# A change to a kernel

A Trainium2 kernel in raw Bass. Each change is traced through the code before it is run; then its result is given, and at the end why.

## The inputs

From the reference program:

~~~python
kernel_name = 'mk_adj_resnorm_d4_adj_r2_87b3a1'
~~~

The reference program's inputs, by name, type and shape:

~~~text
x: float32 [64, 128, 512]
adj: float32 [128, 128]
L0_gnn_bias: float32 [128]
L1_gnn_bias: float32 [512]
L2_gnn_W_lang: float32 [512, 512]
L2_gnn_W_grav: float32 [512, 512]
L2_gnn_W_V: float32 [512, 512]
L2_gnn_W_O: float32 [512, 512]
L2_gnn_gate_logit: float32 []
L2_gnn_log_sigma: float32 []
L3_gnn_bias: float32 [128]
~~~

## The kernel

This version passes the check below. Parts that the changes do not touch are left out, as marked.

~~~python
import concourse.bass as bass
from concourse import mybir
from contextlib import ExitStack, contextmanager
F32 = mybir.dt.float32
F16 = mybir.dt.float16
BF16 = mybir.dt.bfloat16
ALU = mybir.AluOpType
ACT = mybir.ActivationFunctionType
AX_X = mybir.AxisListType.X
ABSMAX = bass.bass_isa.ReduceOp.absmax
RMAX = bass.bass_isa.ReduceOp.max
B, P, N = 64, 128, 512
C = N // P
RUN, BAND = 16, 32
G = 4
NG = B // G
LATE = 2
# ... lines 18 to 25 left out
S_COL = 2.0 ** 15
S_W = 2.0 ** 13
S_AN = 2.0 ** 15
S_SQ = 2.0 ** 6
# ... lines 30 to 35 left out
 NSQ_MAX, SX, SAN, F_B, TMP_A, TMP_B, HALF, TMP_C, PLUS_HALF) = range(25)
NSCAL = 25
def need(eng, sem, value):
    if isinstance(value, int) and value <= 0:
        return
    eng.wait_ge(sem, value)
@contextmanager
def strided(eng, start, end, step):
    with eng.Fori(start // step, end // step) as u:
        yield u * step
def settle(eng, sem, value, idle):
    if isinstance(value, int):
        return need(eng, sem, value)
    eng.wait_ge(sem, value)
    eng.sem_inc(idle, 1)
class Step:
    def __init__(self, i, rem, total):
        self.i, self.rem, self.total = i, rem, total
# ... lines 54 to 59 left out
def pipeline(eng, total, depth, ring, step, ahead=0, special=0):
    head = -(-max(depth + ring, special) // ring) * ring
# ... lines 62 to 77 left out
class Chip:
    def __init__(self, nc, ctx):
        self.nc, self.ctx = nc, ctx
        self.n = 0
        self.taken = []
        self.X = self.sb(ctx, "x_all", [P, B, N])
        self.ident = self.sb(ctx, "ident", [P, P])
        self.ones = self.sb(ctx, "ones", [P, P])
        self.adj = self.sb(ctx, "adj", [P, P])
# ... lines 87 to 89 left out
        self.idle = {e: nc.alloc_semaphore(name=f"idle_{e}") for e in ("sp", "dve", "pool", "act")}
        self.rn_rows = nc.dram_tensor("rn_rows", (B, N), F32, kind="Internal").ap()
    def sb(self, ctx, name, shape, dt=F32):
        self.n += 1
        return ctx.enter_context(self.nc.sbuf_tensor(f"{name}_{self.n}", shape, dt))
    def ps(self, ctx, name, shape=(P, N), dt=F32):
        self.n += 1
        return ctx.enter_context(self.nc.psum_tensor(f"{name}_{self.n}", list(shape), dt))
    def sem(self, name):
        self.n += 1
        self.taken.append(self.nc.alloc_semaphore(name=f"{name}_{self.n}"))
        return self.taken[-1]
    def release_semaphores(self):
        self.nc.clear_and_free_semaphores(self.taken)
        self.taken = []
        self.nc.all_engine_barrier()
    def s(self, k):
        return self.sc[:, k:k + 1]
class Chain:
    def __init__(self, eng, sem):
        self.eng, self.sem, self.n = eng, sem, 0
    def __call__(self, ins):
        self.n += 1
        ins.then_inc(self.sem, 1)
        self.eng.wait_ge(self.sem, self.n)
def upper(d):
    return slice(d * P, N)
class ColumnScales:
    def __init__(self, k, rows_bank, scale, layer, early, tiles):
        self.k, self.scale = k, scale
# ... lines 120 to 131 left out
        self.chain, self.clamped, self.root_r, self.ready, self.stored, self.top = (k.sem(n) for n in (
            "rn_chain", "clamped", "root_ready", "rn_ready", "rn_stored", "nsq_top"))
    def clamp(self, dve):
        k = self.k
        k.nc.vector.tensor_scalar(self.d, self.src, 1.0 / self.scale, 1e-24, ALU.mult, ALU.max).then_inc(self.clamped, 1)
        dve.wait_ge(self.clamped, 1)
        k.nc.vector.tensor_reduce(k.sc[self.rows, NSQ_MAX:NSQ_MAX + 1], self.d, axis=AX_X, op=ALU.max).then_inc(self.top, 1)
    def take_root(self, act):
        act.wait_ge(self.clamped, 1)
        self.k.nc.scalar.activation(self.root, self.d, ACT.Sqrt).then_inc(self.root_r, 1)
    def invert(self, dve):
        dve.wait_ge(self.root_r, 1)
        self.k.nc.vector.reciprocal(self.rn, self.root).then_inc(self.chain, 1)
    def refine(self, dve):
        nc, d, root, rn = self.k.nc, self.d, self.root, self.rn
        dve.wait_ge(self.chain, 1)
        nc.vector.tensor_tensor(root, rn, rn, ALU.mult).then_inc(self.chain, 1)
        dve.wait_ge(self.chain, 2)
        nc.vector.scalar_tensor_tensor(root, d, -0.5 * S_RN, root, ALU.mult, ALU.mult).then_inc(self.chain, 1)
        dve.wait_ge(self.chain, 3)
        nc.vector.scalar_tensor_tensor(rn, root, 1.5 * S_RN, rn, ALU.add, ALU.mult).then_inc(self.ready, 1)
    def store(self, queue):
        queue.wait_ge(self.ready, 1)
        for rows, at in self.runs:
            queue.dma_start(self.k.rn_rows[at], rows).then_inc(self.stored, 16)
    def all_stored(self, eng):
        eng.wait_ge(self.stored, 16 * len(self.runs))
# ... lines 159 to 162 left out
class Operand:
    def __init__(self, k, mix, n, name, regions, sum_col):
        self.k, self.name, self.regions, self.sum_col = k, name, regions, sum_col
        self.scale_col, self.inverse_col = {"wl": (W_WL, M_WL), "wg": (W_WG, M_WG), "m": (W_M, M_M)}[name]
        self.hi, self.lo = mix.w[f"{name}_h"], mix.w[f"{name}_l"]
        self.part, self.q, self.half = mix.part[:, n, :], mix.fro[:, n:n + 1], mix.half[:, n:n + 1]
        self.prod, self.sq, self.sum, self.q_in, self.chain, self.scale_r, self.tmp_r, self.hi_r, self.lo_r = (
            k.sem(f"{name}_{n}") for n in ("product", "squares", "square_sum", "norm_in", "scale_chain", "scale_ready",
                                           "scaled", "hi", "lo"))
# ... lines 172 to 194 left out
        self.k.nc.scalar.activation(self.q, self.sum_col, ACT.Copy, scale=1.0 / (S_F * S_F)).then_inc(self.q_in, 1)
    def scales(self, pool):
# ... lines 197 to 205 left out
        scale = self.k.s(self.scale_col)
# ... lines 207 to 212 left out
    def scale_and_hi_on_vector(self, dve, buf):
        nc = self.k.nc
        dve.wait_ge(self.scale_r, 1)
        for d in range(C):
            for cs, src, scale in self.scaled_pieces(d):
                last = nc.vector.tensor_scalar(buf[:, d, cs], src, scale, None, ALU.mult)
            last.then_inc(self.tmp_r, 1)
        for d in range(C):
            dve.wait_ge(self.tmp_r, d + 1)
            nc.vector.tensor_copy(self.at(self.hi, d, self.cols(d)), buf[:, d, self.cols(d)]).then_inc(self.hi_r, 1)
    def lo_part(self, pool, buf):
        for d in range(C):
            pool.wait_ge(self.hi_r, d + 1)
            pool.tensor_tensor(self.at(self.lo, d, self.cols(d)), buf[:, d, self.cols(d)], self.at(self.hi, d, self.cols(d)),
                               ALU.subtract).then_inc(self.lo_r, 1)
# ... lines 228 to 233 left out
    def lo_direct(self, dve):
        for d in range(C):
            dve.wait_ge(self.hi_r, d + 1 if self.name == "m" else C)
            for cs, src, scale in self.scaled_pieces(d):
                self.k.nc.vector.scalar_tensor_tensor(self.at(self.lo, d, cs), src, scale, self.at(self.hi, d, cs), ALU.mult,
                                                      ALU.subtract).then_inc(self.lo_r, 1)
def packed(banks):
    return [banks[0][:, 0:N], banks[1][:, 0:N - P], banks[2][:, 0:N - 2 * P], banks[1][:, N - P:N]], banks[2][:, N - 1:N]
class MixWeights:
    def __init__(self, k, ctx, w, wl, wg, wv, wo):
        self.k, self.w = k, w
        self.a, self.b = (k.sb(ctx, n, [P, C, N]) for n in ("weights_a", "weights_b"))
        self.sources = {"wl": wl, "wg": wg, "wv": wv, "wo": wo}
        self.win = {}
        self.part = k.sb(ctx, "part_sq", [P, 3, C])
# ... lines 249 to 254 stand in the diff
        for h, half in enumerate(halves):
            sp.dma_start(half.rearrange("p (c n) -> p c n", c=C // 2),
                         self.sources["wv"][h * 2 * P:(h + 1) * 2 * P].rearrange("(c p) n -> p c n", p=P)
# ... lines 258 to 285 stand in the diff
                column = lambda t: t.rearrange("(p o) -> p o", o=1)
                single = lambda t: t.rearrange("(a b) -> a b", a=1).broadcast_to([P, 1])
                for q in range(PARTS):
                    sp.dma_start(k.X[:, per * q:per * (q + 1), :],
                                 x[per * q:per * (q + 1)].rearrange("b l n -> l b n")).then_inc(x_in[q], 16)
                    if q == 1:
                        mix.load(sp, "wl", mix.a)
                    if q == 0:
                        sp.dma_start(k.adj[:], adj).then_inc(small_in, 16)
                        sp.dma_start(k.bias0[:], column(b0)).then_inc(small_in, 16)
                        sp.dma_start(k.bias3[:], column(b3)).then_inc(small_in, 16)
                        sp.dma_start(k.s(GATE), single(gate)).then_inc(small_in, 16)
                        sp.dma_start(k.s(SIG), single(logsig)).then_inc(small_in, 16)
# ... lines 299 to 304 stand in the diff
                pool.wait_ge(zeroed, 1)
                pool.memset(unit_col[:, RUN - 1:RUN], 1.0).then_inc(consts, 1)
                pool.memset(k.ones[:], 1.0).then_inc(consts, 1)
# ... lines 308 to 310 left out
                pool.wait_ge(zeroed, 2)
                pool.affine_select(out=k.ident[:], in_=k.ident[:], compare_op=ALU.not_equal, fill=1.0, base=0,
                                   pattern=[[-1, P]], channel_multiplier=1).then_inc(consts, 1)
# ... lines 314 to 321 stand in the diff
                nc.scalar.activation(k.s(SIG), k.s(SIG), ACT.Exp, scale=-2.0)
                nc.scalar.activation(k.s(GATE), k.s(GATE), ACT.Exp, scale=-1.0)
                for q in range(PARTS):
                    if q == 6:
# ... lines 326 to 338 stand in the diff
                for b in range(B):
                    half, i = b // (2 * RUN), b % (2 * RUN) // 2
# ... lines 341 to 347 stand in the diff
                    if b == 7:
                        pe.wait_ge(mix.win["wl"], 16)
                    if b in (7, 11, 15, 19):
# ... lines 351 to 356 stand in the diff
                dve.wait_ge(small_in, 80)
                nc.vector.tensor_reduce(k.s(M_ADJ), k.adj[:], axis=AX_X, op=ALU.max,
                                        apply_absolute_value=True).then_inc(mx, 1)
                dve.wait_ge(mxall, 1)
                ch(nc.vector.tensor_scalar(k.s(M_ADJ), k.s(M_ADJ), 1e-18, 1.0 / S_W, ALU.max, ALU.mult))
                ch(nc.vector.reciprocal(k.s(W_ADJ), k.s(M_ADJ)))
                tokens.on_vector(k, dve, ch, w2_r)
                dve.wait_ge(sums, B // 2)
                early.clamp(dve)
# ... lines 366 to 516 stand in the diff
    ranks_set, copied, tr, simsum, dsum, open_r, masked, rounds, a_ready, ch_s, scale_r = (k.sem(n) for n in (
        "ranks_set", "copied", "transposed", "sim_sum", "diag_added", "open_columns", "masked", "rounds", "a_ready", "chain",
        "column_scale"))
    SIM = 1.0 / (S_RN * S_RN * B)
    st, sd_r, search, cnt_b, bad_in, bad_row, bad_seen, pick = (k.sem(n) for n in (
        "stats", "deviation", "search", "counts_b", "worst_rows", "worst_in_row", "worst_seen", "pick"))
    STEPS = 6
    MIDDLE = TOPK - 4
    HALF_C = C // 2
    with ExitStack() as ctx:
        raw, sim = ops.kept, ops.sim
# ... lines 528 to 544 left out
        with nc.Block() as block:
            @block.scalar
            def _(act):
                for i in range(C // 2):
                    nc.scalar.activation(raw[:, i, :], pair[i][:], ACT.Copy, scale=SIM).then_inc(copied, 1)
                if mix:
                    for c in range(C):
# ... lines 552 to 554 left out
                        nc.scalar.activation(mix.a[:, c, :], pair[c][:], ACT.Copy).then_inc(mix.woT_c, 1)
# ... lines 556 to 565 left out
                nc.scalar.activation(delta[:], mvs[:, :, 1], ACT.Sqrt).then_inc(sd_r, 1)
# ... lines 567 to 590 left out
            def _(pe):
                def worst_to_row():
                    pe.wait_ge(bad_in, 1)
                    nc.tensor.matmul(dr[0:1, P:2 * P], worst[:], k.ident[:], start=True, stop=True,
                                     skip_group_check=True).then_inc(bad_row, 1)
                def add_degrees(i):
                    pe.wait_ge(a_ready, i + 1)
                    for c in range(C):
                        nc.tensor.matmul(dr[:, c:c + 1], raw[:, i, c * P:(c + 1) * P], k.ones[:, 0:1],
                                         start=(i == 0 and c == 0), stop=(i == C - 1), skip_group_check=True)
# ... lines 601 to 603 left out
                for i in range(C):
                    need(pe, simsum, i - 1)
                    for j in range(C):
# ... lines 607 to 613 stand in the diff
                                                       k.ident[:])
                        last.then_inc(mix.woT_d, 1)
                    pe.wait_ge(mix.win["wg"], 16)
# ... lines 617 to 620 left out
                    pe.wait_ge(mix.win["wv"], 32)
# ... lines 622 to 629 left out
                    pe.wait_ge(mix.m.q_in, 1)
# ... lines 631 to 644 left out
            def _(pool):
# ... lines 646 to 652 left out
                for i in range(C):
                    pool.wait_ge(dsum, i + 1)
                    pool.affine_select(out=work[:, i, :], in_=sim[:, i, :], fill=SENT, **off_diagonal(i)).then_inc(open_r, 1)
# ... lines 656 to 664 left out
            def _(dve):
# ... lines 666 to 691 left out
                def search_step(it):
                    base = it * STEPS + 1
# ... lines 694 to 763 left out
        k.sem(n) for n in (
            "x_hi", "x_lo", "xw_done", "xw_hi", "xw_lo", "out_done", "out_biased", "added", "stats", "moments", "moments2",
            "rstd", "factor1", "shift2", "y_hi", "y_lo", "mix_done", "normed2"))
# ... lines 767 to 770 left out
    an_h, an_l, wa_h, wa_l, kept, sim, dr = ops.an_h, ops.an_l, ops.wa_h, ops.wa_l, ops.kept, ops.sim, ops.degrees
    with ExitStack() as ctx:
        xh, xl = (k.sb(ctx, n, [P, 2, N], F16) for n in ("xh", "xl"))
        wh, wl = (k.sb(ctx, n, [P, 2, N], F16) for n in ("xwh", "xwl"))
# ... lines 775 to 785 left out
        R, depth = 4, 10
        X = k.X
# ... lines 788 to 989 left out
def propagate(k, ops, bias, out, ahead):
# ... lines 991 to 997 left out
    an_h, an_l, wa_h, wa_l, kept, sim, dr = ops.an_h, ops.an_l, ops.wa_h, ops.wa_l, ops.kept, ops.sim, ops.degrees
    stored = [k.sem(f"stored{i}") for i in range(4)]
    with ExitStack() as ctx:
        xh, xl = (k.sb(ctx, n, [P, 2, N], F16) for n in ("xh", "xl"))
        wh, wl = (k.sb(ctx, n, [P, 2, N], F16) for n in ("xwh", "xwl"))
# ... lines 1003 to 1011 left out
        R, depth = 4, 7
        X = k.X
        H = ahead.COUNT + ahead.MORE
# ... lines 1015 to 1192 left out
    def __init__(self, k, ctx, homes=None):
        self.an_h, self.an_l = (k.sb(ctx, n, [P, C, N], F16) for n in ("an_h", "an_l"))
        self.wa_h, self.wa_l = (k.sb(ctx, n, [P, P], F16) for n in ("wa_h", "wa_l"))
        self.kept, self.sim = homes or (k.sb(ctx, n, [P, C, N]) for n in ("kept", "sim"))
        self.degrees = k.ps(ctx, "degrees")
class MixHead:
    def __init__(self, k, ctx):
        self.k = k
        self.xT = k.sb(ctx, "xT0", [P, 2, G, C, P], F16)
        self.tl = k.sb(ctx, "tl", [P, 2, C, N], F16)
        self.homes = (self.xT[:].rearrange("p h j d t -> p (h j d t)").bitcast(F32).rearrange("p (c n) -> p c n", c=C),
                      self.tl[:].rearrange("p h c n -> p (h c n)").bitcast(F32).rearrange("p (c n) -> p c n", c=C))
    def begin(self):
        self.hi_r, self.lo_r, self.landed = (self.k.sem(n) for n in ("head_hi", "head_lo", "head_transposed"))
    def take_hi(self, act, j):
        self.k.nc.scalar.activation(self.tl[:, 0, j, :], self.k.X[:, j, :], ACT.Copy, scale=S_LN).then_inc(self.hi_r, 1)
# ... lines 1209 to 1218 left out
class TokenWeights:
    def __init__(self, k, ctx, b1):
        self.b1 = b1
        self.w2 = k.sb(ctx, "w2", [P, P])
        self.w2h, self.w2l = (k.sb(ctx, n, [P, P], F16) for n in ("w2h", "w2l"))
        self.b1b = k.sb(ctx, "b1_bcast", [P, N])
        self.b1p = k.sb(ctx, "b1_parts", [P, N], BF16)
        self.take3 = k.sb(ctx, "take_parts", [P, P], BF16)
        self.eps = k.sb(ctx, "eps", [P, 2])
    def on_vector(self, k, dve, ch, done):
# ... lines 1229 to 1238 left out
    def on_pool(self, k, pool, weights, arrived):
# ... lines 1240 to 1244 left out
        for row in (0, 32, 64):
# ... lines 1246 to 1259 left out
class LastGroup:
    def __init__(self, k, ctx, ahead):
        self.k, self.first = k, B - G
# ... lines 1263 to 1266 left out
        self.sq = ahead.hi[:, 2 * G:4 * G].rearrange("p j n -> p (j n)").bitcast(F32)
        self.sq_hi, self.sq_lo = ahead.hi[:, 0:G], ahead.lo[:, 0:G]
        self.bn_r, self.mv_r, self.rs_r, self.ln_r, self.sq_r, self.hi_r, self.lo_r, self.sums, self.pick_r = (k.sem(n) for n in (
            "last_stats", "last_moments", "last_rstd", "last_normed", "last_squares", "last_sq_hi", "last_sq_lo",
            "last_sums", "last_pick"))
    def square(self, j):
        return self.sq[:, j * N:(j + 1) * N]
    def moments(self, dve, js):
        nc = self.k.nc
        for j in js:
            nc.vector.bn_stats(self.bn[:, j, :], self.k.X[:, self.first + j, :]).then_inc(self.bn_r, 1)
        for j in js:
            dve.wait_ge(self.bn_r, j + 1)
            nc.vector.bn_aggr(self.mv[:, j, :], self.bn[:, j, :]).then_inc(self.mv_r, 1)
    def scales(self, pool):
# ... lines 1282 to 1293 left out
    def normalise(self, act):
        act.wait_ge(self.rs_r, 4)
        for j in range(G):
            x = self.k.X[:, self.first + j, :]
            self.k.nc.scalar.activation(x, x, ACT.Identity, scale=self.rs[:, 0, j:j + 1],
                                        bias=self.rs[:, 1, j:j + 1]).then_inc(self.ln_r, 1)
    def squares(self, act, js):
        nc = self.k.nc
        for j in js:
            act.wait_ge(self.ln_r, j + 1)
            nc.scalar.activation(self.square(j), self.k.X[:, self.first + j, :], ACT.Square,
                                 scale=S_SQ ** 0.5).then_inc(self.sq_r, 1)
            act.wait_ge(self.sq_r, j + 1)
            nc.scalar.activation(self.sq_hi[:, j, :], self.square(j), ACT.Copy).then_inc(self.hi_r, 1)
    def low_parts(self, pool):
        for j in range(G):
            pool.wait_ge(self.hi_r, j + 1)
            pool.tensor_tensor(self.sq_lo[:, j, :], self.square(j), self.sq_hi[:, j, :], ALU.subtract).then_inc(self.lo_r, 1)
    def add_sums(self, pe, rows_bank):
# ... lines 1313 to 1319 left out
class EarlyProjections:
    COUNT, MORE = 16, 2
    def __init__(self, k, ctx):
        self.w = k.sb(ctx, "adj_scaled", [P, P])
        self.minus = k.sb(ctx, "minus_ident", [P, P], F16)
        self.hi, self.lo = (k.sb(ctx, n, [P, self.COUNT + self.MORE, N], F16) for n in ("early_xwh", "early_xwl"))
    def on_vector(self, k, ch):
        nc = k.nc
        ch(nc.vector.tensor_scalar(k.s(TMP_C), k.s(SX), k.s(W_ADJ), S_EVAC, ALU.mult, ALU.mult))
        ch(nc.vector.tensor_scalar(self.w[:], k.adj[:], k.s(TMP_C), None, ALU.mult))
        ch(nc.vector.tensor_scalar(self.minus[:], k.ident[:], -1.0, None, ALU.mult))
    def begin(self, k, first, banks):
        self.k = k
        self.projected, self.hi_r, self.less_hi, self.lo_r = (k.sem(n) for n in (
            "early_projected", "early_hi", "early_less_hi", "early_lo"))
        self.banks = [first] + [banks[(b - 1) % C] for b in range(1, self.COUNT)]
    def resume(self, k, banks):
        self.more_projected, self.more_hi, self.more_less, self.more_lo = (k.sem(n) for n in (
# ... lines 1338 to 1345 left out
    def subtract_more(self, pe, n):
        pe.wait_ge(self.more_hi, n + 1)
        self.k.nc.tensor.matmul(self.more_banks[n][:], self.minus[:], self.hi[:, self.COUNT + n, :], start=False, stop=True,
                                skip_group_check=True).then_inc(self.more_less, 1)
    def take_more(self, act, n):
        act.wait_ge(self.more_projected, n + 1)
        self.k.nc.scalar.activation(self.hi[:, self.COUNT + n, :], self.more_banks[n][:], ACT.Copy).then_inc(self.more_hi, 1)
        act.wait_ge(self.more_less, n + 1)
        self.k.nc.scalar.activation(self.lo[:, self.COUNT + n, :], self.more_banks[n][:], ACT.Copy).then_inc(self.more_lo, 1)
    def project(self, pe, b):
        need(pe, self.lo_r, b - C + 1)
        for c in range(C):
            cs = slice(c * P, (c + 1) * P)
            last = self.k.nc.tensor.matmul(self.banks[b][:, cs], self.k.X[:, b, cs], self.w[:], start=(c == 0), stop=False,
                                           skip_group_check=True)
        last.then_inc(self.projected, 1)
    def subtract(self, pe, b):
        pe.wait_ge(self.hi_r, b + 1)
        self.k.nc.tensor.matmul(self.banks[b][:], self.minus[:], self.hi[:, b, :], start=False, stop=True,
                                skip_group_check=True).then_inc(self.less_hi, 1)
    def take_hi(self, act, b):
        act.wait_ge(self.projected, b + 1)
        self.k.nc.scalar.activation(self.hi[:, b, :], self.banks[b][:], ACT.Copy).then_inc(self.hi_r, 1)
    def take_lo(self, act, b):
        act.wait_ge(self.less_hi, b + 1)
        self.k.nc.scalar.activation(self.lo[:, b, :], self.banks[b][:], ACT.Copy).then_inc(self.lo_r, 1)
# ... lines 1372 to 1381 stand in the diff
    (xs_hi, xs_lo, xt_in, tl_d, tl_h, tl_l, tg_d, tg_h, tg_l, gl_d, gg_d, tl_c, tg_c, diag_r, dd_r, bc_d, sum_r, mask_r, u_r, e_r,
     k_r, kt_in, kt_h, kt_l, v_d, v_h, v_l, o_d, o_u, bn_r, mv_r, rs_r, nm_r, ln_r, sq_r, sq_h, sq_l, ns_d, ksm, msk_r, consts,
     diag_pow, unit_ready, cleared) = (
        k.sem(n) for n in (
# ... lines 1386 to 1388 left out
            "out_added", "stats", "moments", "rstd", "shift", "normed", "sq_ready", "sq_hi", "sq_lo", "sums_done", "k_chain",
            "mask_ready", "constants", "length_pow", "unit_col_ready", "top_cleared"))
    with ExitStack() as ctx:
        xT = [head.xT, k.sb(ctx, "xT1", [P, 2, G, C, P], F16)]
        tg_hi, tg_lo, v_hi, v_lo = (k.sb(ctx, n, [P, C, N], F16) for n in ("tg_h", "tg_l", "v_h", "v_l"))
        tl_hi, tl_lo = head.tl[:, 0], head.tl[:, 1]
        kT = k.sb(ctx, "kT", [P, 2, G, P], F16)
        dd, gs, es = (k.sb(ctx, n, [P, N]) for n in ("dd", "gs", "es"))
        kernels = dd[:].bitcast(F16)
# ... lines 1398 to 1403 left out
        sq = k.sb(ctx, "sq", [P, N])
# ... lines 1405 to 1407 left out
        pick_r = k.sem("pick_ready")
# ... lines 1409 to 1417 left out
        tiles = xT[0][:].rearrange("p h j d t -> p (h j d t)").bitcast(F32)
        early = ColumnScales(k, rows_bank, S_SQ, 3, True, [tiles[:, i * N:(i + 1) * N] for i in range(3)])
        with nc.Block() as block:
# ... lines 1421 to 1439 left out
            def _(pe):
# ... lines 1441 to 1456 left out
                def gram(slot, bank, t_h, t_l, done):
# ... lines 1458 to 1466 left out
                def norm_sums(g):
# ... lines 1468 to 1471 left out
                    for part in range(2):
                        for j in range(G):
                            last = nc.tensor.matmul(rows_bank[j * BAND:(j + 1) * BAND, :], pick[:], (sq_hi, sq_lo)[part][:, j, :],
                                                    start=(isinstance(g, int) and g == 0 and part == 0), stop=False,
                                                    skip_group_check=True)
# ... lines 1477 to 1777 left out
def build(nc, x, adj, b0, b1, wl, wg, wv, wo, gate, logsig, b3, out):
    with ExitStack() as ctx:
        k = Chip(nc, ctx)
        with ExitStack() as parts:
            w = {f"{n}_{h}": k.sb(parts, f"{n}_{h}", [P, C, N] if n == "m" else [P, TRIANGLE], F16)
                 for n in ("wl", "wg", "m") for h in "hl"}
            head = MixHead(k, parts)
            with ExitStack() as layer:
                ops = GraphOperands(k, layer, head.homes)
                tokens = TokenWeights(k, layer, b1)
# ... lines 1788 to 1796 stand in the diff
            rows_bank = k.ps(ctx, "rows_bank")
            kernel_mix(k, w, rows_bank, head)
            k.release_semaphores()
# ... lines 1800 to 1806 stand in the diff
def kernel(**inputs):
    import numpy as _np
# ... lines 1809 to 1819 left out
    args.append(nc.dram_tensor("out_0_dram", (B, P, N), F32, kind="ExternalOutput").ap())
# ... lines 1821 to 1823 left out
~~~

## The check

Each version is built for the chip and then run in the instruction-level simulator with its race detector on. The run must end, and the outputs must be finite and agree with the reference within bounds. A version can fail by a data race, a semaphore race, a deadlock, NaN or inf, wrong values, a read of memory that it has not written, or a refusal by the build. The simulator fills memory that was never written with NaN and refuses most reads of bytes that still belong to an earlier tile.

## Change 1, to the kernel above

~~~diff
--- before.py
+++ after.py
@@ -249,6 +249,8 @@
         self.fro, self.half = (k.sb(ctx, n, [P, 3]) for n in ("squared_norm", "half_scale"))
     def load(self, sp, name, buf):
         sp.dma_start(buf[:], self.sources[name].rearrange("(c p) n -> p c n", p=P)).then_inc(self.win[name], 16)
+    def load_rows(self, sp, name, buf, c):
+        sp.dma_start(buf[:, c, :], self.sources[name][c * P:(c + 1) * P, :]).then_inc(self.win[name], 16)
     def load_value_weights(self, sp, ops):
         halves = [t[:].rearrange("p c n -> p (c n)").bitcast(F32) for t in (ops.an_h, ops.an_l)]
         self.value = [halves[c // 2][:, c % 2 * N:(c % 2 + 1) * N] for c in range(C)]
@@ -258,28 +260,129 @@
                          ).then_inc(self.win["wv"], 16)
     def arrive(self, *names):
         self.win = {n: self.k.sem(f"{n}_in") for n in names}
-    def during_load(self, ctx):
-        self.arrive("wl")
-        self.lang = Operand(self.k, self, 0, "wl", *packed([self.k.ps(ctx, f"u{i}") for i in range(3)]))
+    def during_load(self, banks):
+        self.arrive("wl", "wg", "wo", "wv")
+        self.lang = Operand(self.k, self, 0, "wl", *packed(banks[0:3]))
     def during_topk(self, pair, diag, spare, tp0, tp1):
         regions, _ = packed([diag, spare, tp1])
         self.grav = Operand(self.k, self, 1, "wg", regions, tp1[:, N - 1:N])
         self.m = Operand(self.k, self, 2, "m", [bank[:] for bank in pair], tp0[:, N - 1:N])
         self.woT_d, self.woT_c = self.k.sem("woT_done"), self.k.sem("woT_copied")
-def load_x(k, x, adj, b0, b3, gate, logsig, mix, rows_bank, tiles, tokens):
+class Similarity:
+    R = 4
+    def __init__(self, k, rows_bank, scale, layer, banks, buffers, late_tiles, shared):
+        self.k, self.layer, self.shared = k, layer, shared
+        self.pair, self.diag = banks
+        self.rnb, self.unit, self.hi, self.lo = buffers
+        self.late = ColumnScales(k, rows_bank, scale, layer, False, late_tiles)
+        self.split = B // 2 if layer == 0 else B - LATE * G
+        self.rn_in = [k.sem(f"rn_in{r}") for r in range(self.R)]
+        self.unit_ready, self.hi_ready, self.lo_even, self.lo_odd, self.gram_done = (k.sem(n) for n in (
+            "unit_ready", "hi_ready", "lo_even_ready", "lo_odd_ready", "gram_done"))
+        self.gmax_all, self.top_r, self.top_root, self.weights_r = (k.sem(n) for n in (
+            "gmax_all", "top_ready", "top_root", "weights_chain"))
+    def lo_of(self, r):
+        return self.lo_odd if self.shared and r % 2 else self.lo_even
+    def lo_count(self, base, r):
+        return base + r // 2 * 2 + 2 if self.shared else base + r + 1
+    def load(self, sp, base):
+        for r in range(self.R):
+            if not isinstance(base, int) or base > 0:
+                settle(sp, self.unit_ready, base + r - self.R + 1, self.k.idle["sp"])
+            row = base + r if self.layer == 0 else B - self.R - base + r
+            sp.dma_start(self.rnb[:, r, :], self.k.rn_rows[row].partition_broadcast(P)).then_inc(self.rn_in[r], 16)
+    def take_unit(self, dve, base, r, start=False):
+        b = base + r
+        dve.wait_ge(self.rn_in[r], (base // self.R + 1) * 16)
+        if not start:
+            dve.wait_ge(self.hi_ready, b - self.R + 1)
+            dve.wait_ge(self.lo_of(r), self.lo_count(base - self.R, r))
+        self.k.nc.vector.tensor_tensor(self.unit[:, r, :], self.k.X[:, b, :], self.rnb[:, r, :],
+                                       ALU.mult).then_inc(self.unit_ready, 1)
+    def lo_on_vector(self, dve, base, r, start=False):
+        b = base + r
+        dve.wait_ge(self.hi_ready, b + 1)
+        if not start:
+            dve.wait_ge(self.gram_done, b - self.R + 1)
+        self.k.nc.vector.tensor_tensor(self.lo[:, r, :], self.unit[:, r, :], self.hi[:, r, :],
+                                       ALU.subtract).then_inc(self.lo_of(r), 2 if self.shared else 1)
+    def units(self, dve, base, start=False):
+        for r in range(self.R):
+            self.take_unit(dve, base, r, start)
+        for r in range(0, self.R, 2 if self.shared else 1):
+            self.lo_on_vector(dve, base, r, start)
+    def lo_on_pool(self, pool, base, start=False):
+        for r in range(1, self.R, 2):
+            b = base + r
+            if not start:
+                settle(pool, self.gram_done, b - self.R + 1, self.k.idle["pool"])
+            settle(pool, self.hi_ready, b + 1, self.k.idle["pool"])
+            pool.tensor_tensor(self.lo[:, r, :], self.unit[:, r, :], self.hi[:, r, :],
+                               ALU.subtract).then_inc(self.lo_of(r), 2 if self.shared else 1)
+    def take_hi(self, act, base, r, start=False):
+        b = base + r
+        act.wait_ge(self.unit_ready, b + 1)
+        if not start:
+            act.wait_ge(self.gram_done, b - self.R + 1)
+        self.k.nc.scalar.activation(self.hi[:, r, :], self.unit[:, r, :], ACT.Copy).then_inc(self.hi_ready, 1)
+    def gram(self, pe, base, r, first=False, final=False):
+        nc, hi, lo, pair, diag = self.k.nc, self.hi, self.lo, self.pair, self.diag
+        pe.wait_ge(self.lo_of(r), self.lo_count(base, r))
+        pe.wait_ge(self.hi_ready, base + r + 1)
+        for i in range(C):
+            stat = hi[:, r, i * P:(i + 1) * P]
+            nc.tensor.matmul(pair[i][:], stat, lo[:, r, :], start=first, stop=False, skip_group_check=True)
+            if i < C - 1:
+                nc.tensor.matmul(pair[i][:, (i + 1) * P:], stat, hi[:, r, (i + 1) * P:], start=False,
+                                 stop=final, skip_group_check=True)
+            last = nc.tensor.matmul(diag[:, i * P:(i + 1) * P], stat, stat, start=(first and i == 0),
+                                    stop=final, skip_group_check=True)
+        last.then_inc(self.gram_done, 1)
+    def grams(self, pe, base, final=False):
+        for r in range(self.R):
+            self.gram(pe, base, r, False, final and r == self.R - 1)
+    def greatest(self, pool):
+        pool.wait_ge(self.late.top, 1)
+        pool.partition_all_reduce(self.k.s(NSQ_MAX), self.k.s(NSQ_MAX), P, RMAX).then_inc(self.gmax_all, 1)
+    def weights(self, dve, ops, ahead):
+        k, nc = self.k, self.k.nc
+        ch = Chain(dve, self.weights_r)
+        dve.wait_ge(self.gmax_all, 1)
+        nc.vector.tensor_scalar(k.s(TMP_A), k.s(NSQ_MAX), 1e-30, None, ALU.max).then_inc(self.top_r, 1)
+        ch(nc.vector.tensor_scalar(ops.wa_h[:], k.adj[:], k.s(W_ADJ), None, ALU.mult))
+        ch(nc.vector.scalar_tensor_tensor(ops.wa_l[:], k.adj[:], k.s(W_ADJ), ops.wa_h[:], ALU.mult, ALU.subtract))
+        dve.wait_ge(self.top_root, 1)
+        ch(nc.vector.reciprocal(k.s(TMP_A), k.s(TMP_B)))
+        ch(nc.vector.tensor_scalar(k.s(SX), k.s(TMP_A), S_COL, None, ALU.mult))
+        if ahead:
+            ahead.on_vector(k, ch)
+    def root_of_greatest(self, act):
+        act.wait_ge(self.top_r, 1)
+        self.k.nc.scalar.activation(self.k.s(TMP_B), self.k.s(TMP_A), ACT.Sqrt).then_inc(self.top_root, 1)
+def load_and_compare(k, ctx_out, x, adj, b0, b3, gate, logsig, mix, rows_bank, ops, tokens):
     nc = k.nc
-    PARTS, RS = 16, 4
+    PARTS, RS, R = 16, 4, Similarity.R
+    pair, diag = [k.ps(ctx_out, f"pair{i}") for i in range(C)], k.ps(ctx_out, "diag")
+    tiles = scratch_tiles(ops)
     x_in = [k.sem(f"x_in{q}") for q in range(PARTS)]
     small_in, consts, zeroed = k.sem("small_in"), k.sem("consts_set"), k.sem("ident_zeroed")
     mx, mxall, chain = k.sem("adj_max"), k.sem("adj_max_all"), k.sem("dve_chain")
     tokens.ident_r = consts
-    sq_ready, sums, b1_in, w2_r = k.sem("sq_ready"), k.sem("sums"), k.sem("b1_in"), k.sem("w2_ready")
+    sq_act, sq_pool, sums, b1_in, w2_r = (k.sem(n) for n in ("sq_on_act", "sq_on_pool", "sums", "b1_in", "w2_ready"))
     per = B // PARTS
+    SHARED = range(6, PARTS)
     with ExitStack() as ctx:
-        sq = k.sb(ctx, "sq", [P, RS, N])
+        sq = mix.b
         unit_col = k.sb(ctx, "unit_col", [P, RUN - 1 + BAND])
-        mix.during_load(ctx)
+        hi, lo = (k.sb(ctx, n, [P, R, N], F16) for n in ("unit_hi", "unit_lo"))
+        mix.during_load(pair)
         early = ColumnScales(k, rows_bank, 1.0, 0, True, tiles)
+        sim = Similarity(k, rows_bank, 1.0, 0, (pair, diag), (ops.sim, ops.kept, hi, lo), tiles, True)
+        def on_pool(b):
+            return b // per in SHARED and b % per == per - 1
+        def made(b):
+            n = sum(on_pool(i) for i in range(b + 1))
+            return (sq_pool, n) if on_pool(b) else (sq_act, b + 1 - n)
         with nc.Block() as block:
             @block.sync
             def _(sp):
@@ -299,6 +402,20 @@
                         sp.dma_start(tokens.b1b[:], tokens.b1.partition_broadcast(P)).then_inc(b1_in, 16)
                 early.store(sp)
                 early.all_stored(sp)
+                for base in range(0, B // 2, R):
+                    sim.load(sp, base)
+                    if base == 2 * R:
+                        sp.wait_ge(mix.lang.lo_r, C)
+                    if 2 * R <= base < 6 * R:
+                        mix.load_rows(sp, "wo", mix.a, base // R - 2)
+                sim.late.all_stored(sp)
+                mix.load_value_weights(sp, ops)
+                with strided(sp, B // 2, B // 2 + 4 * R, R) as base:
+                    sim.load(sp, base)
+                sp.wait_ge(sums, B)
+                mix.load(sp, "wg", mix.b)
+                with strided(sp, B // 2 + 4 * R, B, R) as base:
+                    sim.load(sp, base)
             @block.gpsimd
             def _(pool):
                 pool.memset(unit_col[:], 0.0).then_inc(zeroed, 1)
@@ -314,8 +431,21 @@
                 pool.wait_ge(mx, 1)
                 pool.partition_all_reduce(k.s(M_ADJ), k.s(M_ADJ), P, ABSMAX).then_inc(mxall, 1)
                 tokens.on_pool(k, pool, w2_r, b1_in)
-                mix.lang.scales(pool)
+                for b in range(B):
+                    if b == 9 * per:
+                        mix.lang.scales(pool)
+                    if on_pool(b):
+                        pool.wait_ge(x_in[b // per], 16)
+                        need(pool, sums, b - RS + 1)
+                        pool.tensor_tensor(sq[:, b % RS, :], k.X[:, b, :], k.X[:, b, :], ALU.mult).then_inc(sq_pool, 1)
                 mix.lang.lo_part(pool, mix.a)
+                for base in range(0, 3 * R, R):
+                    sim.lo_on_pool(pool, base, base == 0)
+                sim.late.store(pool)
+                with strided(pool, 3 * R, B, R) as base:
+                    sim.lo_on_pool(pool, base)
+                pool.wait_ge(early.top, 1)
+                sim.greatest(pool)
             @block.scalar
             def _(act):
                 act.wait_ge(small_in, 80)
@@ -326,13 +456,20 @@
                         mix.lang.square(act, mix.a)
                     if q == 8:
                         mix.lang.norm_out(act)
-                    if q == PARTS // 2 + 2:
+                    if q == PARTS // 2 + 1:
                         early.take_root(act)
                     act.wait_ge(x_in[q], 16)
-                    for i in range(per):
-                        b = q * per + i
-                        need(act, sums, b - RS + 1)
-                        nc.scalar.activation(sq[:, b % RS, :], k.X[:, b, :], ACT.Square).then_inc(sq_ready, 1)
+                    for b in range(q * per, (q + 1) * per):
+                        if not on_pool(b):
+                            need(act, sums, b - RS + 1)
+                            nc.scalar.activation(sq[:, b % RS, :], k.X[:, b, :], ACT.Square).then_inc(sq_act, 1)
+                for r in range(R):
+                    sim.take_hi(act, 0, r, True)
+                sim.late.take_root(act)
+                with strided(act, R, B, R) as base:
+                    for r in range(R):
+                        sim.take_hi(act, base, r)
+                sim.root_of_greatest(act)
             @block.tensor
             def _(pe):
                 pe.wait_ge(consts, 5)
@@ -341,7 +478,7 @@
                     j = 2 * half + b % 2
                     if b == B // 2:
                         pe.wait_ge(early.clamped, 1)
-                    pe.wait_ge(sq_ready, b + 1)
+                    pe.wait_ge(*made(b))
                     nc.tensor.matmul(rows_bank[j * BAND:(j + 1) * BAND, :], unit_col[:, RUN - 1 - i:RUN - 1 - i + BAND],
                                      sq[:, b % RS, :], start=(i == 0), stop=(i == RUN - 1),
                                      skip_group_check=True).then_inc(sums, 1)
@@ -351,6 +488,13 @@
                         mix.lang.multiply((b - 7) // 4, chunks(mix.a), chunks(mix.a))
                     if b == 27:
                         mix.lang.sum_squares(pe)
+                pe.wait_ge(mix.lang.tmp_r, C)
+                pe.wait_ge(mix.lang.q_in, 1)
+                for r in range(R):
+                    sim.gram(pe, 0, r, r == 0, False)
+                with strided(pe, R, B - R, R) as base:
+                    sim.grams(pe, base)
+                sim.grams(pe, B - R, True)
             @block.vector
             def _(dve):
                 ch = Chain(dve, chain)
@@ -366,151 +510,83 @@
                 early.invert(dve)
                 early.refine(dve)
                 mix.lang.scale_and_hi_on_vector(dve, mix.a)
-def similarity(k, ctx_out, rows_bank, scale, layer, mix, ops, ahead, last):
+                sim.units(dve, 0, True)
+                dve.wait_ge(sums, B)
+                sim.late.clamp(dve)
+                sim.units(dve, R)
+                sim.late.invert(dve)
+                sim.units(dve, 2 * R)
+                sim.late.refine(dve)
+                with strided(dve, 3 * R, B, R) as base:
+                    sim.units(dve, base)
+                sim.weights(dve, ops, None)
+    return pair, diag
+def similarity(k, ctx_out, rows_bank, scale, ops, ahead, last):
     nc = k.nc
-    if mix:
-        mix.arrive("wg", "wo", "wv")
-    pair = [k.ps(ctx_out, f"pair{i}") for i in range(C)]
-    diag = k.ps(ctx_out, "diag")
-    R = 4
-    gmax_all, top_r, top_root, weights_r = (k.sem(n) for n in ("gmax_all", "top_ready", "top_root", "weights_chain"))
-    late = ColumnScales(k, rows_bank, scale, layer, False, scratch_tiles(ops))
-    split = B // 2 if layer == 0 else B - LATE * G
-    rn_in = [k.sem(f"rn_in{r}") for r in range(R)]
-    unit_ready, hi_ready, lo_ready, gram_done = k.sem("unit_ready"), k.sem("hi_ready"), k.sem("lo_ready"), k.sem("gram_done")
+    R = Similarity.R
+    pair, diag = [k.ps(ctx_out, f"pair{i}") for i in range(C)], k.ps(ctx_out, "diag")
     with ExitStack() as ctx:
-        rnb, unit = ops.sim, ops.kept
-        hi = k.sb(ctx, "unit_hi", [P, R, N], F16)
-        lo = k.sb(ctx, "unit_lo", [P, R, N], F16)
+        hi, lo = (k.sb(ctx, n, [P, R, N], F16) for n in ("unit_hi", "unit_lo"))
+        sim = Similarity(k, rows_bank, scale, 3, (pair, diag), (ops.sim, ops.kept, hi, lo), scratch_tiles(ops), False)
         with nc.Block() as block:
             @block.sync
             def _(sp):
-                def load(b, r):
-                    if not isinstance(b, int) or b >= R:
-                        settle(sp, unit_ready, b - R + 1, k.idle["sp"])
-                    row = b if layer == 0 else B - R - (b - r) + r
-                    sp.dma_start(rnb[:, r, :], k.rn_rows[row].partition_broadcast(P)).then_inc(rn_in[r], 16)
-                for r in range(R):
-                    load(r, r)
-                if mix:
-                    mix.load(sp, "wg", mix.b)
-                    mix.load(sp, "wo", mix.a)
-                with strided(sp, R, split, R) as base:
-                    for r in range(R):
-                        load(base + r, r)
-                late.all_stored(sp)
-                if mix:
-                    mix.load_value_weights(sp, ops)
-                with strided(sp, split, B, R) as base:
-                    for r in range(R):
-                        load(base + r, r)
+                sim.load(sp, 0)
+                with strided(sp, R, sim.split, R) as base:
+                    sim.load(sp, base)
+                sim.late.all_stored(sp)
+                with strided(sp, sim.split, B, R) as base:
+                    sim.load(sp, base)
             @block.gpsimd
             def _(pool):
-                if last:
-                    last.scales(pool)
-                    last.low_parts(pool)
-                late.store(pool)
-                pool.wait_ge(late.top, 1)
-                pool.partition_all_reduce(k.s(NSQ_MAX), k.s(NSQ_MAX), P, RMAX).then_inc(gmax_all, 1)
+                last.scales(pool)
+                last.low_parts(pool)
+                sim.late.store(pool)
+                sim.greatest(pool)
             @block.tensor
             def _(pe):
-                def gram(b, r, first, final):
-                    pe.wait_ge(lo_ready, b + 1)
-                    pe.wait_ge(hi_ready, b + 1)
-                    for i in range(C):
-                        stat = hi[:, r, i * P:(i + 1) * P]
-                        nc.tensor.matmul(pair[i][:], stat, lo[:, r, :], start=first, stop=False, skip_group_check=True)
-                        if i < C - 1:
-                            nc.tensor.matmul(pair[i][:, (i + 1) * P:], stat, hi[:, r, (i + 1) * P:], start=False,
-                                             stop=final, skip_group_check=True)
-                        last = nc.tensor.matmul(diag[:, i * P:(i + 1) * P], stat, stat, start=(first and i == 0),
-                                                stop=final, skip_group_check=True)
-                    last.then_inc(gram_done, 1)
                 for r in range(R):
-                    gram(r, r, r == 0, False)
-                head = R
-                if last:
-                    head = 5 * R
-                    for b in range(R, head):
-                        gram(b, b % R, False, False)
-                    last.add_sums(pe, rows_bank)
-                with strided(pe, head, B - R, R) as base:
-                    for r in range(R):
-                        gram(base + r, r, False, False)
-                for r in range(R):
-                    gram(B - R + r, r, False, r == R - 1)
+                    sim.gram(pe, 0, r, r == 0, False)
+                for base in range(R, 5 * R, R):
+                    sim.grams(pe, base)
+                last.add_sums(pe, rows_bank)
+                with strided(pe, 5 * R, B - R, R) as base:
+                    sim.grams(pe, base)
+                sim.grams(pe, B - R, True)
             @block.vector
             def _(dve):
-                def units(base, start):
-                    for r in range(R):
-                        b = base + r
-                        dve.wait_ge(rn_in[r], (b // R + 1) * 16 if isinstance(b, int) else (base // R + 1) * 16)
-                        if not start:
-                            dve.wait_ge(hi_ready, b - R + 1)
-                            dve.wait_ge(lo_ready, b - R + 1)
-                        nc.vector.tensor_tensor(unit[:, r, :], k.X[:, b, :], rnb[:, r, :], ALU.mult).then_inc(unit_ready, 1)
-                    for r in range(R):
-                        b = base + r
-                        dve.wait_ge(hi_ready, b + 1)
-                        if not start:
-                            dve.wait_ge(gram_done, b - R + 1)
-                        nc.vector.tensor_tensor(lo[:, r, :], unit[:, r, :], hi[:, r, :], ALU.subtract).then_inc(lo_ready, 1)
-                units(0, True)
-                head = R
-                if last:
-                    head = 6 * R
-                    last.moments(dve, range(0, 2))
-                    units(R, False)
-                    last.moments(dve, range(2, G))
-                    for base in range(2 * R, head, R):
-                        units(base, False)
-                    dve.wait_ge(last.sums, 1)
-                late.clamp(dve)
-                units(head, False)
-                late.invert(dve)
-                units(head + R, False)
-                late.refine(dve)
-                with strided(dve, head + 2 * R, B, R) as base:
-                    units(base, False)
-                ch = Chain(dve, weights_r)
-                dve.wait_ge(gmax_all, 1)
-                nc.vector.tensor_scalar(k.s(TMP_A), k.s(NSQ_MAX), 1e-30, None, ALU.max).then_inc(top_r, 1)
-                ch(nc.vector.tensor_scalar(ops.wa_h[:], k.adj[:], k.s(W_ADJ), None, ALU.mult))
-                ch(nc.vector.scalar_tensor_tensor(ops.wa_l[:], k.adj[:], k.s(W_ADJ), ops.wa_h[:], ALU.mult, ALU.subtract))
-                dve.wait_ge(top_root, 1)
-                ch(nc.vector.reciprocal(k.s(TMP_A), k.s(TMP_B)))
-                ch(nc.vector.tensor_scalar(k.s(SX), k.s(TMP_A), S_COL, None, ALU.mult))
-                if ahead:
-                    ahead.on_vector(k, ch)
+                sim.units(dve, 0, True)
+                last.moments(dve, range(0, 2))
+                sim.units(dve, R)
+                last.moments(dve, range(2, G))
+                for base in range(2 * R, 6 * R, R):
+                    sim.units(dve, base)
+                dve.wait_ge(last.sums, 1)
+                sim.late.clamp(dve)
+                sim.units(dve, 6 * R)
+                sim.late.invert(dve)
+                sim.units(dve, 7 * R)
+                sim.late.refine(dve)
+                with strided(dve, 8 * R, B, R) as base:
+                    sim.units(dve, base)
+                sim.weights(dve, ops, ahead)
             @block.scalar
             def _(act):
-                def split(b, r, start):
-                    act.wait_ge(unit_ready, b + 1)
-                    if not start:
-                        act.wait_ge(gram_done, b - R + 1)
-                    nc.scalar.activation(hi[:, r, :], unit[:, r, :], ACT.Copy).then_inc(hi_ready, 1)
-                for r in range(R):
-                    split(r, r, True)
-                head = R
-                if last:
-                    head = 6 * R
-                    for b in range(R, 3 * R):
-                        split(b, b % R, False)
-                    last.normalise(act)
-                    for b in range(3 * R, 4 * R):
-                        split(b, b % R, False)
-                    last.squares(act, range(0, 2))
-                    for b in range(4 * R, 4 * R + 2):
-                        split(b, b % R, False)
-                    last.squares(act, range(2, G))
-                    for b in range(4 * R + 2, head):
-                        split(b, b % R, False)
-                late.take_root(act)
-                with strided(act, head, B, R) as base:
+                def split(first, end):
+                    for b in range(first, end):
+                        sim.take_hi(act, b // R * R, b % R, b < R)
+                split(0, 3 * R)
+                last.normalise(act)
+                split(3 * R, 4 * R)
+                last.squares(act, range(0, 2))
+                split(4 * R, 4 * R + 2)
+                last.squares(act, range(2, G))
+                split(4 * R + 2, 6 * R)
+                sim.late.take_root(act)
+                with strided(act, 6 * R, B, R) as base:
                     for r in range(R):
-                        split(base + r, r, False)
-                act.wait_ge(top_r, 1)
-                nc.scalar.activation(k.s(TMP_B), k.s(TMP_A), ACT.Sqrt).then_inc(top_root, 1)
+                        sim.take_hi(act, base, r)
+                sim.root_of_greatest(act)
     return pair, diag
 def neighbours(k, pair, diag, spare, ops, mix, ahead):
     nc = k.nc
@@ -607,7 +683,7 @@
                         last = nc.tensor.transpose(tp[i % 2][:, j * P:(j + 1) * P], raw[:, j, i * P:(i + 1) * P], k.ident[:])
                     last.then_inc(tr, 1)
                 if mix:
-                    pe.wait_ge(mix.win["wo"], 16)
+                    pe.wait_ge(mix.win["wo"], 16 * C)
                     for c in range(C):
                         for r in range(C):
                             last = nc.tensor.transpose(pair[c][:, r * P:(r + 1) * P], mix.a[:, r, c * P:(c + 1) * P],
@@ -1372,10 +1448,6 @@
 def scratch_tiles(ops):
     h, l = (t[:].rearrange("p c n -> p (c n)").bitcast(F32) for t in (ops.an_h, ops.an_l))
     return h[:, 0:N], h[:, N:2 * N], l[:, 0:N]
-def select_neighbours(k, rows_bank, scale, layer, mix, ops, ahead=None, last=None):
-    with ExitStack() as banks:
-        pair, diag = similarity(k, banks, rows_bank, scale, layer, mix, ops, ahead, last)
-        neighbours(k, pair, diag, rows_bank, ops, mix, ahead)
 def kernel_mix(k, w, rows_bank, head):
     nc, X, idle = k.nc, k.X, k.idle["dve"]
     DIAG, SMALL = 5, 15
@@ -1788,9 +1860,9 @@
                 with ExitStack() as buffers:
                     mix = MixWeights(k, buffers, w, wl, wg, wv, wo)
                     rows_bank = k.ps(buffers, "rows_bank")
-                    load_x(k, x, adj, b0, b3, gate, logsig, mix, rows_bank, scratch_tiles(ops), tokens)
-                    k.release_semaphores()
-                    select_neighbours(k, rows_bank, 1.0, 0, mix, ops)
+                    with ExitStack() as banks:
+                        pair, diag = load_and_compare(k, banks, x, adj, b0, b3, gate, logsig, mix, rows_bank, ops, tokens)
+                        neighbours(k, pair, diag, rows_bank, ops, mix, None)
                     k.release_semaphores()
                 propagate_and_mix_tokens(k, ops, k.bias0, tokens, head)
                 k.release_semaphores()
@@ -1800,7 +1872,10 @@
         with ExitStack() as layer:
             ops = GraphOperands(k, layer)
             ahead = EarlyProjections(k, layer)
-            select_neighbours(k, rows_bank, S_SQ, 3, None, ops, ahead=ahead, last=LastGroup(k, layer, ahead))
+            last = LastGroup(k, layer, ahead)
+            with ExitStack() as banks:
+                pair, diag = similarity(k, banks, rows_bank, S_SQ, ops, ahead, last)
+                neighbours(k, pair, diag, rows_bank, ops, None, ahead)
             propagate(k, ops, k.bias3, out, ahead)
 _INS = ['x', 'adj', 'L0_gnn_bias', 'L1_gnn_bias', 'L2_gnn_W_lang', 'L2_gnn_W_grav', 'L2_gnn_W_V', 'L2_gnn_W_O',
         'L2_gnn_gate_logit', 'L2_gnn_log_sigma', 'L3_gnn_bias']
~~~

### Trace

1. Hunks in order.
 - `load_rows` is added: one 128-row DMA into `buf[:, c, :]`, +16 on `win[name]`.
 - `during_load` takes banks and arrives wl, wg, wo and wv.
 - `Similarity` collects the unit/hi/lo/gram code. With `shared`, odd rows of lo go to Pool on `lo_odd`, stepping by 2.
 - `load_and_compare` merges load and layer-0 similarity. `sq` becomes `mix.b`, and `pair[0:3]` replace the `u` banks.
 - The SP, Pool, ACT, PE and DVE bodies follow; squares split over `sq_act` and `sq_pool`.
 - `similarity` is now layer 3 only. `neighbours` waits `16 * C` for wo. `build` drops one `release_semaphores` and `select_neighbours`.

2. Square counters. per = 4, so `on_pool(b)` holds for b = 27, 31, …, 63.
 - b=0 waits sq_act 1. At b=27, n=1 and the wait is sq_pool 1. At b=28 it is sq_act 28; ACT has made 0..26 (27 squares) and b=28 is the 28th. At b=63, n=10 and the wait is sq_pool 10.
 - Slot 3 at b=27: Pool waits sums 24, so PE has read the slot of b=23, which ACT wrote. Each semaphore has one incrementing engine.

3. Does `sq = mix.b` clash with a weight load? `mix.b` is [P, 4, 512] and RS = 4, so the shape fits. wg goes there after `sp.wait_ge(sums, B)`, when every square has been consumed. The wl path is called with `mix.a` everywhere. Clean.

4. Startup waits, searched for a cycle.
 - Pool reaches `mix.lang.scales(pool)` at b=36, having made 27, 31 and 35; b=35 needs sums 32.
 - `q_in` comes from ACT at q=8, which needs PE's `sum_squares` after b=27, available since Pool made 27 first. ACT `square` at q=6 needs the multiplies at PE b=7..19.
 - PE at b=32 waits `early.clamped`. DVE clamps at sums 32, which needs squares 0..31 only.
 - ACT `early.take_root` at q=9 waits the same clamp. Before it, ACT's last square is b=34, needing sums 31. DVE `invert` follows that root, then the lang scaling, whose scale Pool produced at b=36. No cycle. The inside of `scales` is left out.

5. PSUM reuse. The lang product lies in `pair[0..2]`, and gram 0 starts with `start=True` in all four pair banks.
 - Readers include the DVE scaling (`tmp_r`, 4 increments) and ACT reading `sum_col` (`q_in`). PE waits `mix.lang.tmp_r, C` and `mix.lang.q_in, 1` before gram 0. `lo_part` reads `mix.a`, not the banks.
 - In between PE writes only `rows_bank` and `sum_col`. In `diag` only i=0 of the first gram starts; later column blocks find clear bits and overwrite. Five banks replace three during loading, the count similarity used before beside the same outer banks.

6. lo counters, shared. DVE makes r=0,2 and Pool makes r=1,3, each adding 2.
 - `lo_count(base, r)` is base+2 for r=0,1 and base+4 for r=2,3. At base 0, lo_even goes 2, 4; at base 4, 6, 8; at base 60, 62, 64. lo_odd is the same.
 - Unshared: +1 per row on lo_even, wait base+r+1. Both match.
 - Is an increment of 2 legal on a compute instruction? The Trainium skill's overview gives compute semaphores an increment of 1 against 16 for DMA. It names no refusal of 2, and printed code takes the amount as an argument. Nothing shown settles this, so a residual doubt remains.

7. Slot reuse over four slots.
 - unit[r]: DVE waits `hi_ready` b-3 and the lo count of base-4, covering ACT, its own and Pool's readers.
 - hi[r]: ACT waits `gram_done` b-3, which PE posts after lo of that row existed, covering the subtractors too.
 - lo[r]: both writers wait gram_done b-3. At base 4, r=1 that is 2; at base 60, r=3 it is 60.
 - rnb[r]: SP waits unit_ready base+r-3. rn_in[r] reaches (base/4+1)·16, and the next DMA on it starts only after the prior unit was made.

8. Does Pool see a finished unit? It waits `hi_ready` b+1, posted by ACT after reading that unit. Inputs F32 and F16 with F16 output match the existing `lo_part`. Each partition stays on its own core.

9. X before its reads. DVE's first units read X[0..3] after DVE waited sums 32. From base 4 it has waited sums 64. PE's sums stand on squares made after `x_in`, so all the data has landed.

10. early and late share `tiles`. The row choice inside `ColumnScales` is left out, but even full overlap would be ordered. `late.clamp` comes after `sim.units(dve, 0, True)`, whose `rn_in` DMAs SP issues after `early.all_stored(sp)`. ACT's early root is closed by `root_r`.
 `load_value_weights` overwrites these bytes only after `sim.late.all_stored(sp)`, and the late stores follow `ready`.

11. Late path for a cycle.
 - DVE: units 0, sums 64, clamp, units 4, invert, units 8, refine. ACT: hi 0..3, `late.take_root`, then base 4 onward.
 - Pool: lo for bases 0, 4, 8, then `late.store`. DVE needs Pool's lo only up to base 4 for units 8, and Pool's third lo needs grams up to 8 rows. PE gets them from rounds 0 and 1.
 - SP stops at late.all_stored after loading rows 0..31, well ahead of what DVE uses before refine. It completes.

12. wo into `mix.a`. At base 8 SP waits `mix.lang.lo_r, C`. lo_part is the last reader, after `hi_r`. Four rows (c=0..3) at bases 8..20 give 64, matching `16 * C`; only the full count is awaited. `win` holds wg, wo and wv from `arrive`, and no release now comes between load and neighbours.

13. Greatest norm. Pool waits early.top and late.top before the all-reduce, as both halves of NSQ_MAX are written in this block. DVE `weights` waits gmax_all; ACT's root waits top_r. W_ADJ was closed by the earlier chain.

14. Space: the 8 KiB `sq` goes, and two F16 [P,4,512] buffers of 4 KiB each come. The load phase does not grow.

15. Layer 3. The row index B-4-base+r equals the old one. Split at 56, PE head 5R, DVE head 6R and ACT order are unchanged; `split` passes `b < R` as start. `LastGroup` is built before the banks, as before.

16. Semaphores held together in layer 0 rise by one phase, to an estimated 110 to 130 from the printed names against the 256 on the core, of which some are reserved. There is likely room.

17. No fault was followed to a failure. The riskiest new access is the first gram writing `pair` banks that held the lang product, closed by `pe.wait_ge(mix.lang.tmp_r, C)` and the `q_in` wait. The increment by 2 is the main residual doubt. A pass is expected.

Verdict before the run: it passes the check (chance of passing: 82 in 100).

### Result

The version passed the check. It also gave the right result on a Trainium2 chip.

## Why change 1 passed

A near version deadlocked:

~~~text
DeadlockException: Deadlock detected!
simulate(): machine quiescent with 14 timeline(s) still parked — deadlock:
  Core 0: DVE waits for an instruction of its own.
  The program has branches, so an instruction said to be still to come may never run.
  Core 0: DVE is stuck at I-8696 (TensorTensor, kernel.py:300): lo_even_ready_339 (Sem125) is 4 and must be >= 5. DVE I-8703 (TensorTensor, kernel.py:307) would add 1, but comes 4 instructions after this wait, on the same engine; 31 more instructions would add to it.
  Core 0:
~~~

From that version to this one:

~~~diff
--- before.py
+++ after.py
@@ -283,7 +283,7 @@
             "gmax_all", "top_ready", "top_root", "weights_chain"))
     def lo_of(self, r):
-        return self.lo_odd if r % 2 else self.lo_even
+        return self.lo_odd if self.shared and r % 2 else self.lo_even
     def lo_count(self, base, r):
-        return base // 2 + r // 2 + 1
+        return base + r // 2 * 2 + 2 if self.shared else base + r + 1
     def load(self, sp, base):
         for r in range(self.R):
@@ -297,5 +297,5 @@
         if not start:
             dve.wait_ge(self.hi_ready, b - self.R + 1)
-            dve.wait_ge(self.lo_of(r), self.lo_count(base, r) - 2)
+            dve.wait_ge(self.lo_of(r), self.lo_count(base - self.R, r))
         self.k.nc.vector.tensor_tensor(self.unit[:, r, :], self.k.X[:, b, :], self.rnb[:, r, :],
                                        ALU.mult).then_inc(self.unit_ready, 1)
@@ -306,5 +306,5 @@
             dve.wait_ge(self.gram_done, b - self.R + 1)
         self.k.nc.vector.tensor_tensor(self.lo[:, r, :], self.unit[:, r, :], self.hi[:, r, :],
-                                       ALU.subtract).then_inc(self.lo_of(r), 1)
+                                       ALU.subtract).then_inc(self.lo_of(r), 2 if self.shared else 1)
     def units(self, dve, base, start=False):
         for r in range(self.R):
@@ -319,5 +319,5 @@
             settle(pool, self.hi_ready, b + 1, self.k.idle["pool"])
             pool.tensor_tensor(self.lo[:, r, :], self.unit[:, r, :], self.hi[:, r, :],
-                               ALU.subtract).then_inc(self.lo_of(r), 1)
+                               ALU.subtract).then_inc(self.lo_of(r), 2 if self.shared else 1)
     def take_hi(self, act, base, r, start=False):
         b = base + r
@@ -529,7 +529,4 @@
         hi, lo = (k.sb(ctx, n, [P, R, N], F16) for n in ("unit_hi", "unit_lo"))
         sim = Similarity(k, rows_bank, scale, 3, (pair, diag), (ops.sim, ops.kept, hi, lo), scratch_tiles(ops), False)
-        lo_all = sim.lo_even
-        sim.lo_of = lambda r: lo_all
-        sim.lo_count = lambda base, r: base + r + 1
         with nc.Block() as block:
             @block.sync
~~~

The tightest place is the slot-reuse wait in `take_unit`, on DVE, which in layer 3 also makes all the lo parts it waits for.

In layer 3 (`shared` False), four rows are done after `units(dve, 0, True)`, so `lo_even` is 4. Round base=4 takes all four units before any new lo. Here `self.lo_count(base - self.R, r)` asks for base+r-3: 1, 2, 3, 4. All are met.

The near version wrote `self.lo_count(base, r) - 2`. That suits only its shared formula `base // 2 + r // 2 + 1`, where one round adds 2 per semaphore. For layer 3 it replaced `lo_count` with `base + r + 1`, where a round adds 4. The wait became base+r-1: 3, 4, 5, 6. At r=2 it needs 5 with the semaphore at 4. This is exactly "is 4 and must be >= 5". The instruction that would add comes "4 instructions after this wait, on the same engine". This rule, that DVE cannot pass its own wait, comes from the message. The message does not name the layer, but near layer 0 asks base // 2 + r // 2 - 1 (1, 1, 2, 2 at base 4), never more than the base // 2 that the earlier rounds add to each semaphore, so the arithmetic fixes it as layer 3.

Shared mode now asks 2, 2, 4, 4 at base 4, and each semaphore reached 4 in round 0.

The trace in hindsight. Step 7 decided it with "the lo count of base-4", though its worked lo numbers are for `gram_done`. Step 6 recounted the unshared wait only in `gram`, as "wait base+r+1". The layer 3 reuse wait, where the near version stuck, was never run with numbers: 1 to 4 against 4 at base 4.



Step 6's doubt about an increment of 2 is settled: the build and the simulator took it, and the chip run gave the right result. Step 16's total is an estimate, but the build did allot the semaphores. Steps 4, 5 and 10 lean on left-out bodies of `Operand` and `ColumnScales`; ACT's squares of the product in step 5 are among them.

To carry over. When two modes share a wait helper but count differently, evaluate each wait for a previous round in both modes at every slot of the first round that reuses the slots. Check that any increment it needs from the same engine comes earlier in that engine's program.
